# A change to a kernel

A Trainium2 kernel in raw Bass. Each change is traced through the code before it is run; then its result is given, and at the end why.

## The inputs

The reference program's inputs, by name, type and shape:

~~~text
x: float32 [8, 256, 128]
ctx_1024: float32 [8, 512, 128]
g_xattn: float32 [1]
g_ffn: float32 [1]
L0_xattn_ln_gamma: float32 [128]
L0_xattn_ln_beta: float32 [128]
L0_xattn_w_q: float32 [128, 1024]
L0_xattn_w_kv: float32 [128, 2048]
L0_xattn_w_out: float32 [1024, 128]
L0_xattn_b_out: float32 [128]
L0_xattn_gate: float32 [1]
L0_ffn_gate_w: float32 [128, 8]
L0_ffn_w1: float32 [8, 128, 512]
L0_ffn_w2: float32 [8, 512, 128]
~~~

## The kernel

This version passes the check below. Parts that the changes do not touch are left out, as marked.

~~~python
from contextlib import ExitStack
import concourse.bass as bass
from concourse import mybir
F32 = mybir.dt.float32
F32R = mybir.dt.float32r
F16 = mybir.dt.float16
BF16 = mybir.dt.bfloat16
U32 = mybir.dt.uint32
ALU = mybir.AluOpType
ACT = mybir.ActivationFunctionType
AX = mybir.AxisListType
P = 128
def gated_block(nc, x, ctx_1024, g_xattn, g_ffn, ln_gamma, ln_beta, w_q, w_kv, w_out, b_out, gate,
                gate_w, w1, w2, out):
    B, SQ, D = x.shape
    SK = ctx_1024.shape[1]
    INNER = w_q.shape[1]
    DH = 64
    H = INNER // DH
    PAIRS = H // 2
    QT = SQ // P
    KT = SK // P
    TT = B * QT
    E, _, F = w1.shape
    FT = F // P
    CAP = 160
    SLOTS = E * CAP
    ST_TILES = SLOTS // P
    SCALE = float(DH) ** -0.5
    EPS = 1e-5
    KQ = SK + SQ
    H_KHI, H_QHI, H_KLO, H_QLO = 0, SK, KQ, KQ + SK
    HLW = 2 * KQ
    LIFT = 7.0
    AHEAD = 2
    DROPPED = 4096.0
    ROW = 2 * D + 2
    R_X, R_ID, R_PROB = D, 2 * D, 2 * D + 1
    table = nc.dram_tensor("experts_table", (SLOTS, ROW), F32).ap()
    with ExitStack() as ctx:
        def sb(name, shape, dt):
            return ctx.enter_context(nc.sbuf_tensor(name, shape, dt))
        def pb(name, shape, dt=F32):
            return ctx.enter_context(nc.psum_tensor(name, shape, dt))
        def sem(name):
            return ctx.enter_context(nc.semaphore(name))
# ... lines 47 to 53 left out
        w_lo = sb("w_lo", [P, 3 * INNER], F32R)
# ... lines 55 to 60 left out
        HL = sb("HL", [P, 2, HLW], F32R)
        VH = sb("VH", [P, KT, H, DH + 2], F16)
        VL = sb("VL", [P, KT, H, DH], F16)
        P32 = sb("P32", [P, 2, QT, 2 * SK], F32)
        PARTS = sb("PARTS", [P, 2, QT, 2, 2 * SK], F16)
        PT = sb("PT", [P, 2, QT, 2, 2, KT, P], F16)
        parts32 = PARTS[:].rearrange("p a q s n -> p (a q s n)").bitcast(F32)
        wraw = sb("wraw", [P, 3 * INNER], F32)
        MXL = sb("MXL", [P, 2, QT, 2, 2], F32)
        NB = sb("NB", [P, 2, QT, 2], F32)
        rden = sb("rden", [P, 2, 2 * QT], F32)
        O = sb("O", [P, QT, INNER], F32)
        OT = sb("OT", [P, QT * PAIRS, P], F32)
# ... lines 74 to 104 left out
        XN = sb("XN", [P, QT, D], F32)
        XS = sb("XS", [P, SQ], F32)
# ... lines 107 to 148 left out
        w_hi_done = sem("w_hi_done")
        w_lo_done = sem("w_lo_done")
        w_lo_rest_done = sem("w_lo_rest_done")
        xt_psum = sem("xt_psum")
        xt_f32 = sem("xt_f32")
# ... lines 154 to 159 left out
        kq_hi_done = sem("kq_hi_done")
        kq_lo_done = sem("kq_lo_done")
        max_done = sem("max_done")
        bias_done = sem("bias_done")
# ... lines 164 to 208 left out
        def slots(b):
            for hp in range(PAIRS):
                yield b * PAIRS + hp, hp
        def back(b, hp, k):
            return (b, hp - k) if hp >= k else (b - 1, hp - k + PAIRS)
        def is_last(b):
            return isinstance(b, int) and b == B - 1
        def is_first(b):
            return isinstance(b, int) and b == 0
        def each_batch(body):
            for b in range(B):
                body(b)
        def v_group(b, hp):
            if hp >= PAIRS - 2:
                return None if is_last(b) else (b + 1, 0, hp - PAIRS + 2)
            return (b, 0, hp + 2) if hp < 2 else (b, 1, hp - 2)
        OT_STEPS = {4: (0, 0), 6: (0, 1), 0: (1, 2), 2: (1, 3)}
        def ot_group(b, hp):
            if hp not in OT_STEPS or (is_first(b) and OT_STEPS[hp][0]):
                return None
            return (b - OT_STEPS[hp][0], OT_STEPS[hp][1])
        def transposed_value(j):
            return 16 * (j // 2 + 1)
        PROJECT_STEP = 3
        CTX_STEP = 1
        VALUES_BEHIND = 2
        def next_pair(b, hp, k):
            return (b, hp + k) if hp + k < PAIRS else (b + 1, hp + k - PAIRS)
        HALF = INNER // 2
        W_PARTS = [(c, half) for half in range(2) for c in (1, 0, 2)]
        def w_cols(part):
            c, half = W_PARTS[part]
            return slice(c * INNER + half * HALF, c * INNER + (half + 1) * HALF)
        X_STATS_STEP, XN_STEP, X_STEP = 0, 2, 3
        def x_tiles(b):
            return range(b * QT, b * QT + QT)
        def x_bank(b):
            return psEF[:, 768:768 + SQ] if b else psO
        def kq_bank(j):
            return psCD if j == 1 else psEF
        def score_bank(qt):
            return psCD if qt else psAB
        V_BANKS = [psX, psO]
        psV = psEF[:, 0:512]
        FFN_BANKS = [psAB[:, 0:512], psCD[:, 0:512]]
        psEF2 = psEF[:].rearrange("p (i n) -> p i n", i=2)
        STORE_STEP, TOKT_STEP, LOGITS_STEP, RANKS_STEP = 4, 5, 6, 7
        BO_STEP, BIAS_STEP = 2, 3
        ROUTE = 14
        FULL = float(E * CAP - 1)
        OUT_GROUPS = ST_TILES // 2
        ROWS_AFTER = [-(-2 * P * (i + 1) // CAP) - 1 for i in range(OUT_GROUPS)]
        ROWS_BEFORE = [-(-(e + 1) * CAP // (4 * P)) for e in range(E)]
        LATE_ROWS = 3
        block = ctx.enter_context(nc.Block())
        @block.sync
        def _(sp):
            def load_w(part):
                c, half = W_PARTS[part]
                cols = slice(half * HALF, (half + 1) * HALF)
                src = w_q[:, cols] if c == 0 else w_kv[:, (c - 1) * INNER + half * HALF:(c - 1) * INNER + (half + 1) * HALF]
                sp.dma_start(wraw[:, w_cols(part)], src).then_inc(w_in[part], 16)
            sp.dma_start(X1[:, 0:QT, :], x_t[:, 0:QT, :]).then_inc(x_in, 16)
# ... lines 272 to 281 left out
            def x1_store(b):
                sp.wait_ge(x1_done, B - 1 + QT if is_last(b) else b + 1)
                sp.dma_start(out_b[b], x_now).then_inc(x1_out, 16)
            sp.dma_start(bo[:], b_out.rearrange("(o n) -> o n", o=1).to_broadcast([P, D])).then_inc(bo_in, 16)
# ... lines 286 to 290 left out
            def transpose_parts(j, qt):
                par = j % 2
                sp.wait_ge(plo_done, 2 * j + qt + 1)
                if j >= 2 and qt == 0:
                    sp.wait_ge(pv_done, j - 1)
                sp.dma_start_transpose(PT[:, par, qt].rearrange("p s h k n -> p (s h k) n"),
                                       PARTS[:, par, qt].rearrange("p s n -> p (s n)")).then_inc(pt_in[qt][par], 16)
            def batch(b):
                for j, hp in slots(b):
                    if hp == 0 and b == 1:
                        for e in range(E):
                            sp.dma_start(w2s[:, e], w2[e].rearrange("(c p) d -> p c d", p=P)).then_inc(w2_in, 16)
                    if is_first(b) and hp:
                        sp.dma_start(w1s[:, hp, :], w1[hp]).then_inc(exp_w_in, 16)
                    if hp == CTX_STEP + 1 and b + 2 < B:
                        sp.wait_ge(ctxt_psum, b + 2)
                        sp.dma_start(ctx_raw[:], ctx_t[b + 2]).then_inc(ctx_in, 16)
                    for qt in range(QT):
                        transpose_parts(j, qt)
                    if hp == STORE_STEP and not is_first(b):
                        x1_store(b - 1)
            each_batch(batch)
            x1_store(B - 1)
            sp.wait_ge(scattered, 32 + 16 * TT)
            for i in range(3):
                tiles = slice(4 * i, min(4 * i + 4, ST_TILES))
                sp.dma_start(xe[:, tiles, :], table.rearrange("(t p) d -> p t d", p=P)[:, tiles, :]).then_inc(xe_in[i], 16)
            sp.wait_ge(x1_out, 16 * B)
            sp.wait_ge(out_done, 16 * ST_TILES)
        @block.gpsimd
        def _(pool):
# ... lines 322 to 328 left out
            def x_rstd(b):
                ts = slice(b * QT, b * QT + QT)
                if b == 0:
                    pool.wait_ge(xvv_done, 1)
                else:
                    pool.wait_ge(xmv_done, b * QT + QT)
                    pool.tensor_scalar(vv[:, ts], mv[:, ts, 1], 1.0 + EPS, EPS * EPS, ALU.mult, ALU.add).then_inc(xvv_done, 1)
                    pool.wait_ge(xvv_done, b + 1)
                pool.tensor_tensor(rstd[:, ts], vv[:, ts], mhalf[:, ts], ALU.pow).then_inc(xrstd_done, 1)
            def xn(b):
                pool.wait_ge(xrstd_done, b + 1)
                pool.wait_ge(xt_psum, b)
                for q, t in enumerate(x_tiles(b)):
                    pool.tensor_scalar(XN[:, q, :], X1[:, t, :], mv[:, t, 0:1], rstd[:, t:t + 1], ALU.subtract,
                                       ALU.mult).then_inc(xn_done, 1)
            def xt_lo(b):
                pool.wait_ge(xt_hi_done, b + 1)
                pool.tensor_tensor(xT_lo[:, b % 2, :], XS[:], xT_hi[:, b % 2, :].bitcast(F32),
                                   ALU.subtract).then_inc(xt_lo_done, 1)
# ... lines 348 to 363 left out
            for part in range(3, 6):
                cs = w_cols(part)
                pool.wait_ge(w_hi_done, part + 1)
                pool.tensor_tensor(w_lo[:, cs], wraw[:, cs], w_hi[:, cs].bitcast(F32), ALU.subtract)\
                    .then_inc(w_lo_rest_done, 1)
            pool.wait_ge(zeros_done, 1)
            for i in range(2):
# ... lines 371 to 373 left out
            def token_rstd(b):
                if is_last(b):
                    pool.wait_ge(vv_done, b + 1)
                else:
                    pool.wait_ge(mv_done, b * QT + QT)
                    pool.tensor_scalar(vv[:, 0:QT], mv[:, 0:QT, 1], EPS, None, ALU.add).then_inc(vv_done, 1)
                    pool.wait_ge(vv_done, b + 1)
                pool.tensor_tensor(rstd[:, 0:QT], vv[:, 0:QT], mhalf[:, 0:QT], ALU.pow).then_inc(rstd_done, 1)
            def tokens(b):
                pool.wait_ge(rstd_done, b + 1)
                for q in range(QT):
                    pool.tensor_scalar(tok[:, q, :], x_now[:, q, :], mv[:, q, 0:1], rstd[:, q:q + 1], ALU.subtract,
                                       ALU.mult).then_inc(tok_done, 1)
            def mark_first(b):
                pool.wait_ge(route, b * ROUTE + 5)
                for t in range(QT):
                    pool.tensor_scalar(hot[:, t, :], iota_e[:, t, :], place3[:, t, 1:2], None, ALU.is_equal)\
                        .then_inc(hot_done, 1)
            def scatter(b):
                pool.wait_ge(slot_done, b + 1)
                pool.wait_ge(scattered, 32 + b * 16 * QT)
                pool.wait_ge(x1_out, 16 * b + 16)
                pool.tensor_copy(row[:, :, R_ID], ids[:, b * QT:b * QT + QT]).then_inc(id_done, 1)
                pool.wait_ge(id_done, b + 1)
                for t in range(QT):
                    pool.indirect_dma_start(out=table, out_offset=bass.IndirectOffsetOnAxis(slot_now[:, t:t + 1], 0),
                                            in_=row[:, t, :], in_offset=None, bounds_check=SLOTS - 1,
                                            oob_is_err=False).then_inc(scattered, 16)
            def batch(b):
                for j, hp in slots(b):
                    if hp == X_STATS_STEP + 1 and not is_last(b):
                        x_rstd(b + 1)
                    if hp == XN_STEP and not is_last(b):
                        xn(b + 1)
                    if hp == BIAS_STEP:
                        pool.wait_ge(bo_scaled, 1)
                        i = b * QT
                        pool.tensor_tensor(X1[:, i:i + QT, :], X1[:, i:i + QT, :],
                                           bo[:].unsqueeze(1).to_broadcast([P, QT, D]), ALU.add).then_inc(x_biased, 1)
                    if hp == PROJECT_STEP + 1 and not is_first(b):
                        token_rstd(b - 1)
                        tokens(b - 1)
                    if hp == X_STEP + 2 and not is_last(b):
                        xt_lo(b + 1)
                    if hp == 0 and b > 1:
                        scatter(b - 2)
                    for qt in range(QT):
                        par = hp % 2
                        pool.wait_ge(phi_done[qt], j + 1)
                        if j >= 2:
                            pool.wait_ge(pt_in[qt][par], transposed_value(j - 2))
                        pool.tensor_tensor(PARTS[:, par, qt, 1], P32[:, par, qt], PARTS[:, par, qt, 0],
                                           ALU.subtract).then_inc(plo_done, 1)
                    if hp == LOGITS_STEP and not is_first(b):
                        mark_first(b - 1)
            each_batch(batch)
# ... lines 430 to 441 left out
        def _(act):
            def split_w(part):
                cs = w_cols(part)
                act.wait_ge(w_in[part], 16)
                act.activation(w_hi[:, cs], wraw[:, cs], ACT.Copy).then_inc(w_hi_done, 1)
            def xt_hi(b):
                act.wait_ge(xt_psum, b + 1)
                if b:
                    act.wait_ge(xt_lo_done, b)
                act.activation(XS[:], x_bank(b)[:, 0:SQ], ACT.Identity, bias=norm_q[:, 1:2],
                               scale=norm_q[:, 0:1]).then_inc(xt_f32, 1)
                act.wait_ge(xt_f32, b + 1)
                act.activation(xT_hi[:, b % 2, :], XS[:], ACT.Copy).then_inc(xt_hi_done, 1)
            def ctxt_hi(b):
                act.wait_ge(ctxt_psum, b + 1)
                act.activation(cT_hi[:, b % 2, :], psX[:], ACT.Copy).then_inc(ctxt_hi_done, 1)
            def kq_hi(b, hp):
                j = b * PAIRS + hp
                act.wait_ge(kq_psum, j + 1)
                act.activation(HL[:, hp % 2, H_KHI:H_KHI + KQ], kq_bank(j)[:, 0:KQ], ACT.Copy).then_inc(kq_hi_done, 1)
            def v_hi(b, half, kt, bank=psV):
                n = b * 2 * KT + half * KT + kt
                act.wait_ge(v_psum, n + 1)
                act.activation(VH[:, kt, 8 * half:8 * half + 8, 0:DH],
                               bank[:].rearrange("p (h d) -> p h d", d=DH), ACT.Copy).then_inc(v_hi_done, 1)
            def tokt_copy(b, bank=psX):
                act.wait_ge(tokt_psum, b + 1)
                act.activation(tT[:], bank[:, 0:QT * P], ACT.Copy).then_inc(tokt_done, 1)
            def router_exp(b):
                act.wait_ge(route, b * ROUTE + 2)
                act.activation(lexp[:], cand[:], ACT.Exp).then_inc(lexp_done, 1)
            def ot_copy(b, i, bank=psX):
                act.wait_ge(ot_psum, b * 4 + i + 1)
                if i < 2 and not is_first(b):
                    act.wait_ge(proj_psum, b)
                act.activation(OT[:, 4 * i:4 * i + 4, :], bank[:].rearrange("p (t c) -> p t c", c=P),
                               ACT.Copy).then_inc(ot_done, 1)
            def exps(b, hp, qt):
                j = b * PAIRS + hp
                par = hp % 2
                act.wait_ge(bias_done, 2 * j + qt + 1)
                if j >= 2:
                    act.wait_ge(plo_done, 2 * j - 4 + qt + 1)
                for h in range(2):
                    last = act.activation(P32[:, par, qt, SK * h:SK * h + SK], score_bank(qt)[:, SK * h:SK * h + SK],
                                          ACT.Exp, bias=NB[:, par, qt, h:h + 1])
                last.then_inc(exp_done, 1)
            def phi_second(b, hp):
                j = b * PAIRS + hp
                act.wait_ge(exp_done, 2 * j + 2)
                if j >= 2:
                    act.wait_ge(pt_in[1][hp % 2], transposed_value(j - 2))
                act.activation(PARTS[:, hp % 2, 1, 0], P32[:, hp % 2, 1], ACT.Copy).then_inc(phi_done[1], 1)
            split_w(0)
            ctxt_hi(0)
            act.wait_ge(small_in, 32)
            act.activation(norm_q[:], norm_in[:], ACT.Copy, scale=SCALE).then_inc(norm_scaled, 1)
            act.wait_ge(norm_scaled, 1)
            xt_hi(0)
            split_w(1)
            split_w(2)
            kq_hi(0, 0)
            kq_hi(0, 1)
            for part in range(3, 6):
                split_w(part)
            v_hi(0, 0, 0, V_BANKS[0])
            v_hi(0, 0, 1, V_BANKS[1])
            act.wait_ge(tgates_in, 48)
            act.activation(tgates[:], gates[:], ACT.Tanh).then_inc(tgate_done, 1)
            def batch(b):
                for j, hp in slots(b):
                    if not (is_last(b) and hp + AHEAD >= PAIRS):
                        kq_hi(*next_pair(b, hp, AHEAD))
                    exps(b, hp, 0)
                    exps(b, hp, 1)
                    if ot_group(b, hp):
                        ot_copy(*ot_group(b, hp))
                    if hp == CTX_STEP and not is_last(b):
                        ctxt_hi(b + 1)
                    if hp == TOKT_STEP and not is_first(b):
                        tokt_copy(b - 1)
                    if v_group(b, hp):
                        v_hi(*v_group(b, hp))
                    phi_second(b, hp)
                    if hp == X_STEP and not is_last(b):
                        xt_hi(b + 1)
                    if hp == LOGITS_STEP and not is_first(b):
                        router_exp(b - 1)
            each_batch(batch)
            ot_copy(B - 1, 2, psEF[:, 512:1024])
            ot_copy(B - 1, 3, FFN_BANKS[0])
            tokt_copy(B - 1, FFN_BANKS[1])
            router_exp(B - 1)
            def rows_in(i):
                n = min(4, ST_TILES - 4 * i)
                act.wait_ge(xet_psum, i + 1)
                act.activation(xeT[:, 512 * i:512 * i + n * P], FFN_BANKS[i % 2][:, 0:n * P], ACT.Copy).then_inc(xet_done, 1)
            rows_in(0)
            rows_in(1)
            for e in range(E):
                if e == LATE_ROWS:
                    rows_in(2)
                for i in range(2):
                    act.wait_ge(h_psum, 2 * e + i + 1)
                    if e >= 2:
                        act.wait_ge(y_psum, e - 1)
                    act.activation(hT[:, e % 2, 2 * i:2 * i + 2, :],
                                   psEF2[:, i, 0:2 * CAP].rearrange("p (f c) -> p f c", f=2), ACT.Relu).then_inc(h_done, 1)
        @block.vector
        def _(dve):
            def x_moments(b):
                for t in x_tiles(b):
                    dve.bn_stats(stats[:, t, :], X1[:, t, :]).then_inc(xstats_done, 1)
                for t in x_tiles(b):
                    dve.wait_ge(xstats_done, t + 1)
                    dve.bn_aggr(mv[:, t, :], stats[:, t, :]).then_inc(xmv_done, 1)
                dve.wait_ge(xmv_done, b * QT + QT)
                ts = slice(b * QT, b * QT + QT)
                if b == 0:
                    dve.tensor_scalar(vv[:, ts], mv[:, ts, 1], 1.0 + EPS, EPS * EPS, ALU.mult, ALU.add)\
                       .then_inc(xvv_done, 1)
            def split_w(part):
                cs = w_cols(part)
                dve.wait_ge(w_hi_done, part + 1)
                dve.tensor_tensor(w_lo[:, cs], wraw[:, cs], w_hi[:, cs].bitcast(F32), ALU.subtract).then_inc(w_lo_done, 1)
            def xn(b):
                dve.wait_ge(xrstd_done, b + 1)
                for q, t in enumerate(x_tiles(b)):
                    dve.tensor_scalar(XN[:, q, :], X1[:, t, :], mv[:, t, 0:1], rstd[:, t:t + 1], ALU.subtract,
                                      ALU.mult).then_inc(xn_done, 1)
            def xt_lo(b):
                dve.wait_ge(xt_hi_done, b + 1)
                dve.tensor_tensor(xT_lo[:, b % 2, :], XS[:], xT_hi[:, b % 2, :].bitcast(F32),
                                  ALU.subtract).then_inc(xt_lo_done, 1)
            def ctxt_lo(b):
                dve.wait_ge(ctxt_hi_done, b + 1)
                dve.tensor_tensor(cT_lo[:, b % 2, :], psX[:], cT_hi[:, b % 2, :].bitcast(F32), ALU.subtract).then_inc(ctxt_lo_done, 1)
            def kq_lo(b, hp):
                j = b * PAIRS + hp
                dve.wait_ge(kq_hi_done, j + 1)
                hl = HL[:, hp % 2, :]
                dve.tensor_tensor(hl[:, H_KLO:H_KLO + KQ], kq_bank(j)[:, 0:KQ],
                                  hl[:, H_KHI:H_KHI + KQ].bitcast(F32), ALU.subtract).then_inc(kq_lo_done, 1)
            def v_lo(b, half, kt, bank=psV):
                n = b * 2 * KT + half * KT + kt
                dve.wait_ge(v_hi_done, n + 1)
                dve.tensor_tensor(VL[:, kt, 8 * half:8 * half + 8, :], bank[:].rearrange("p (h d) -> p h d", d=DH),
                                  VH[:, kt, 8 * half:8 * half + 8, 0:DH], ALU.subtract).then_inc(v_lo_done, 1)
            def row_max(b, hp, qt):
                j = b * PAIRS + hp
                par = hp % 2
                dve.wait_ge(score_psum, 2 * j + qt + 1)
                dve.tensor_reduce(MXL[:, par, qt, :, 0], score_bank(qt)[:].rearrange("p (h n) -> p h n", h=2), AX.X, ALU.max,
                                  negate=True).then_inc(max_done, 1)
                dve.wait_ge(max_done, 2 * j + qt + 1)
                dve.tensor_reduce(NB[:, par, qt, :], MXL[:, par, qt], AX.X, ALU.add).then_inc(bias_done, 1)
            def phi_first(b, hp):
                j = b * PAIRS + hp
                dve.wait_ge(exp_done, 2 * j + 1)
                if j >= 2:
                    dve.wait_ge(pt_in[0][hp % 2], transposed_value(j - 2))
                dve.tensor_copy(PARTS[:, hp % 2, 0, 0], P32[:, hp % 2, 0]).then_inc(phi_done[0], 1)
            def normalise_heads(b, hp):
                j = b * PAIRS + hp
                sums = psO[:, 0:2 * QT * (DH + 1)].rearrange("p (g d) -> p g d", d=DH + 1)
                dve.wait_ge(pv_done, j + 1)
                dve.reciprocal(rden[:, hp % 2, :], sums[:, :, DH]).then_inc(rden_done, 1)
                dve.wait_ge(rden_done, j + 1)
                if hp % 2 == 0 and not is_first(b):
                    dve.wait_ge(ot_psum, b * 4 - 4 + hp // 2 + 1)
                o = O[:, :, P * hp:P * hp + P].rearrange("p q (h d) -> p h q d", h=2)
                dve.tensor_tensor(o, sums[:, :, 0:DH].rearrange("p (h q) d -> p h q d", h=2),
                                  rden[:, hp % 2, :].rearrange("p (h q) -> p h q", h=2).unsqueeze(3)
                                  .to_broadcast([P, 2, QT, DH]), ALU.mult).then_inc(norm_done, 1)
            def add_attention(b, banks=None):
                dve.wait_ge(proj_psum, b + 1)
                dve.wait_ge(x_biased, b + 1)
                dve.wait_ge(scattered, 32 + b * 16 * QT)
                if banks:
                    for q, bank in enumerate(banks):
                        dve.scalar_tensor_tensor(out=x_now[:, q, :], in0=bank[:, 0:D], scalar=gscale[:, 0:1],
                                                 in1=X1[:, b * QT + q, :], op0=ALU.mult, op1=ALU.add).then_inc(x1_done, 1)
                    return
                dve.scalar_tensor_tensor(out=x_now, in0=psX[:, 0:QT * D].rearrange("p (q d) -> p q d", q=QT),
                                         scalar=gscale[:, 0:1], in1=X1[:, bass.ds(b * QT, QT), :], op0=ALU.mult,
                                         op1=ALU.add).then_inc(x1_done, 1)
            def token_moments(b):
                dve.wait_ge(x1_done, B - 1 + QT if is_last(b) else b + 1)
                dve.tensor_copy(mark[:], gscale[:])
                for q in range(QT):
                    dve.bn_stats(stats[:, q, :], x_now[:, q, :]).then_inc(stats_done, 1)
                dve.wait_ge(stats_done, b * QT + QT)
                dve.tensor_copy(mark[:], gscale[:])
                for q in range(QT):
                    dve.bn_aggr(mv[:, q, :], stats[:, q, :]).then_inc(mv_done, 1)
                dve.wait_ge(mv_done, b * QT + QT)
                if is_last(b):
                    dve.tensor_scalar(vv[:, 0:QT], mv[:, 0:QT, 1], EPS, None, ALU.add).then_inc(vv_done, 1)
            def tokens(b):
                dve.wait_ge(rstd_done, b + 1)
                for q in range(QT):
                    dve.tensor_scalar(tok[:, q, :], x_now[:, q, :], mv[:, q, 0:1], rstd[:, q:q + 1], ALU.subtract,
                                      ALU.mult).then_inc(tok_done, 1)
            def wide(a):
                return a.unsqueeze(2).to_broadcast([P, QT, E])
            def choose(b):
                n = b * ROUTE
                lg = ps_logits.rearrange("p (t e) -> p t e", e=E)
                dve.wait_ge(logit_psum, b + 1)
                dve.tensor_reduce(lmax[:], lg, AX.X, ALU.max).then_inc(route, 1)
                dve.wait_ge(route, n + 1)
                dve.tensor_tensor(cand[:], lg, wide(lmax[:]), ALU.subtract).then_inc(route, 1)
                for t in range(QT):
                    dve.scalar_tensor_tensor(out=winners[:, t, :], in0=lg[:, t, :], scalar=lmax[:, t:t + 1],
                                             in1=iota_e[:, t, :], op0=ALU.is_equal, op1=ALU.mult).then_inc(route, 1)
                dve.wait_ge(route, n + 4)
                dve.tensor_reduce(place3[:, :, 1], winners[:], AX.X, ALU.min).then_inc(route, 1)
            def place(b):
                n = b * ROUTE
                ranks = ps_ranks.rearrange("p (t e) -> p t e", e=E)
                dve.wait_ge(pos_psum, b + 1)
                dve.tensor_tensor(rank_hot[:], ranks[:, 0:QT, :], hot, ALU.mult).then_inc(route, 1)
                dve.tensor_copy(taken[:], ranks[:, QT, :]).then_inc(route, 1)
                dve.wait_ge(lexp_done, b + 1)
                dve.tensor_reduce(lsum[:], lexp[:], AX.X, ALU.add).then_inc(route, 1)
                dve.wait_ge(route, n + 6)
                dve.tensor_reduce(place3[:, :, 0], rank_hot[:], AX.X, ALU.add).then_inc(route, 1)
                dve.wait_ge(route, n + 8)
                dve.reciprocal(prob1[:], lsum[:]).then_inc(route, 1)
                dve.wait_ge(route, n + 9)
                for t in range(QT):
                    dve.tensor_scalar(place3[:, t, 2:3], place3[:, t, 0:1], FULL + CAP, DROPPED, ALU.is_gt, ALU.mult)\
                       .then_inc(route, 1)
                dve.wait_ge(route, n + 10)
                for t in range(QT):
                    dve.tensor_scalar(row[:, t, R_PROB:R_PROB + 1], prob1[:, t:t + 1], tgates[:, 2:3], None, ALU.mult)\
                       .then_inc(route, 1)
                dve.wait_ge(route, n + 14)
                with nc.allow_low_precision(reason="whole numbers below 8192"):
                    dve.tensor_reduce(slot_now[:], place3[:], AX.X, ALU.add).then_inc(slot_done, 1)
            dve.wait_ge(x_in, 16)
            x_moments(0)
            xn(0)
            split_w(0)
            ctxt_lo(0)
            xt_lo(0)
            split_w(1)
            split_w(2)
            kq_lo(0, 0)
            kq_lo(0, 1)
            dve.wait_ge(pool_consts, 2)
            for kt in range(2):
                v_lo(0, 0, kt, V_BANKS[kt])
            def batch(b):
                for j, hp in slots(b):
                    row_max(b, hp, 0)
                    row_max(b, hp, 1)
                    if not (is_last(b) and hp + AHEAD >= PAIRS):
                        kq_lo(*next_pair(b, hp, AHEAD))
                    if hp == PROJECT_STEP and not is_first(b):
                        phi_first(b, hp)
                        add_attention(b - 1)
                        token_moments(b - 1)
                        normalise_heads(*back(b, hp, VALUES_BEHIND))
                    else:
                        if j >= VALUES_BEHIND:
                            normalise_heads(*back(b, hp, VALUES_BEHIND))
                        phi_first(b, hp)
                    if hp == X_STATS_STEP and not is_last(b):
                        if is_first(b):
                            dve.wait_ge(x_rest_in, 16)
                        x_moments(b + 1)
                    if hp == CTX_STEP and not is_last(b):
                        ctxt_lo(b + 1)
                    if v_group(b, hp):
                        v_lo(*v_group(b, hp))
                    if hp == LOGITS_STEP and not is_first(b):
                        choose(b - 1)
                    if hp == RANKS_STEP and not is_first(b):
                        place(b - 1)
                    if is_first(b) and hp == BO_STEP:
                        dve.wait_ge(tgate_done, 1)
                        dve.tensor_tensor(gscale[:], tgates[:, 0:1], tgates[:, 1:2], ALU.mult).then_inc(gscale_done, 1)
                        dve.wait_ge(gscale_done, 1)
                        dve.wait_ge(bo_in, 16)
                        dve.tensor_scalar(bo[:], bo[:], gscale[:, 0:1], None, ALU.mult).then_inc(bo_scaled, 1)
                        dve.wait_ge(ident_zero, 4)
                        dve.wait_ge(pool_consts, 5)
            each_batch(batch)
            normalise_heads(B - 1, PAIRS - 2)
            normalise_heads(B - 1, PAIRS - 1)
            add_attention(B - 1, [psX, psEF[:, 0:512]])
            token_moments(B - 1)
            tokens(B - 1)
            choose(B - 1)
            place(B - 1)
            for i in range(3):
                dve.wait_ge(xe_in[i], 16)
            dve.tensor_scalar(empty[:], xe[:, :, R_ID], 0.0, DROPPED, ALU.is_equal, ALU.mult).then_inc(target_done, 1)
            dve.wait_ge(target_done, 1)
            dve.scalar_tensor_tensor(out=target[:], in0=xe[:, :, R_ID], scalar=-1.0, in1=empty[:], op0=ALU.add,
                                     op1=ALU.add).then_inc(target_done, 1)
            def y_rows(i):
                dve.wait_ge(yrow_psum, i + 1)
                for n in range(2):
                    t = 2 * i + n
                    dve.scalar_tensor_tensor(out=yrows[:, t, :], in0=FFN_BANKS[i % 2][:, P * n:P * n + P],
                                             scalar=xe[:, t, R_PROB:R_PROB + 1], in1=xe[:, t, R_X:R_X + D],
                                             op0=ALU.mult, op1=ALU.add).then_inc(final_done, 1)
            for e in range(E):
                dve.wait_ge(y_psum, e + 1)
                dve.tensor_copy(yT[:, e * CAP:(e + 1) * CAP], [psO, psX][e % 2][:, 0:CAP]).then_inc(y_done, 1)
                for i in range(OUT_GROUPS):
                    if ROWS_AFTER[i] == e:
                        y_rows(i)
        @block.tensor
        def _(pe):
            def matmul3(dst, hi_l, lo_l, hi_r, lo_r):
                pe.matmul(dst, hi_l, hi_r, start=True, stop=False)
                pe.matmul(dst, hi_l, lo_r, start=False, stop=False)
                return pe.matmul(dst, lo_l, hi_r, start=False, stop=True)
            x_free = [None]
            ef_free = []
            def wait_x(free_when):
                if x_free[0]:
                    pe.wait_ge(*x_free[0])
                x_free[0] = free_when
            def ctx_transposes(b):
                pe.wait_ge(ctx_in, 16 * b + 16)
                wait_x((ctxt_lo_done, b + 1))
                for kt in range(KT):
                    last = pe.transpose(psX[:, P * kt:P * kt + P], ctx_raw[:, kt, :], ident[:])
                last.then_inc(ctxt_psum, 1)
            def k_project(b, hp):
                j = b * PAIRS + hp
                if j == AHEAD:
                    pe.wait_ge(kq_lo_done, 1)
                elif j > AHEAD:
                    pe.wait_ge(kq_lo_done, j)
                    for free_when in ef_free:
                        pe.wait_ge(*free_when)
                    ef_free.clear()
                pe.wait_ge(ctxt_lo_done, b + 1)
                k_cols = slice(INNER + P * hp, INNER + P * hp + P)
                matmul3(kq_bank(j)[:, 0:SK], w_hi[:, k_cols], w_lo[:, k_cols], cT_hi[:, b % 2, :], cT_lo[:, b % 2, :])
            def q_project(b, hp):
                q_cols = slice(P * hp, P * hp + P)
                if hp == 0:
                    pe.wait_ge(xt_lo_done, b + 1)
                matmul3(kq_bank(b * PAIRS + hp)[:, SK:KQ], w_hi[:, q_cols], w_lo[:, q_cols], xT_hi[:, b % 2, :],
                        xT_lo[:, b % 2, :])\
                    .then_inc(kq_psum, 1)
            def v_project(b, half, kt, bank=psV, behind=None):
                v_free = (v_lo_done, b * 2 * KT + half * KT + kt + 1)
                if behind is not None:
                    pe.wait_ge(kq_lo_done, min(behind + 1, B * PAIRS))
                    ef_free.append(v_free)
                elif bank is psX:
                    wait_x(v_free)
                else:
                    pe.wait_ge(xt_f32, 1)
                pe.wait_ge(ctxt_lo_done, b + 1)
                cs = slice(P * kt, P * kt + P)
                ws = slice(2 * INNER + 512 * half, 2 * INNER + 512 * half + 512)
                matmul3(bank[:], cT_hi[:, b % 2, cs], cT_lo[:, b % 2, cs], w_hi[:, ws], w_lo[:, ws]).then_inc(v_psum, 1)
            def scores(b, hp, qt):
                j = b * PAIRS + hp
                hl = HL[:, hp % 2, :]
                if qt == 0:
                    pe.wait_ge(kq_lo_done, j + 1)
                elif j == 0:
                    pe.wait_ge(kq_lo_done, 2)
                if j:
                    pe.wait_ge(exp_done, 2 * j - 2 + qt + 1)
                for k, q in ((H_KHI, H_QHI), (H_KLO, H_QHI), (H_KHI, H_QLO)):
                    for h in range(2):
                        rows = slice(64 * h, 64 * h + 64)
                        last = pe.matmul(score_bank(qt)[:, SK * h:SK * h + SK], hl[rows, q + P * qt:q + P * qt + P],
                                         hl[rows, k:k + SK], start=(q == H_QHI and k == H_KHI), stop=(q == H_QLO))
                last.then_inc(score_psum, 1)
            def values(b, hp):
                j = b * PAIRS + hp
                par = hp % 2
                if j:
                    pe.wait_ge(norm_done, j)
                else:
                    pe.wait_ge(row_consts, 1)
                if hp % 4 == 0:
                    pe.wait_ge(v_lo_done, b * 2 * KT + KT * (hp // 4 + 1))
                for qt in range(QT):
                    pe.wait_ge(pt_in[qt][par], transposed_value(j))
                    for h in range(2):
                        head = 2 * hp + h
                        g = (h * QT + qt) * (DH + 1)
                        for kt in range(KT):
                            phi, plo = PT[:, par, qt, 0, h, kt, :], PT[:, par, qt, 1, h, kt, :]
                            first_, last_ = kt == 0, kt == KT - 1
                            pe.matmul(psO[:, g:g + DH + 1], phi, VH[:, kt, head, 0:DH + 1], start=first_, stop=False)
                            pe.matmul(psO[:, g:g + DH], phi, VL[:, kt, head, :], start=False, stop=False)
                            last = pe.matmul(psO[:, g:g + DH + 1], plo, VH[:, kt, head, 0:DH + 1], start=False,
                                             stop=last_)
                last.then_inc(pv_done, 1)
            def o_transposes(b, i, bank=psX):
                if bank is psX:
                    wait_x((ot_done, b * 4 + i + 1))
                pe.wait_ge(norm_done, b * PAIRS + 2 * i + 2)
                for n in range(4):
                    pair, qt = divmod(4 * i + n, QT)
                    last = pe.transpose(bank[:, P * n:P * n + P], O[:, qt, P * pair:P * pair + P], ident[:])
                last.then_inc(ot_psum, 1)
            def tok_transposes(b, bank=psX):
                if bank is psX:
                    wait_x((tokt_done, b + 1))
                pe.wait_ge(tok_done, b * QT + QT)
                for q in range(QT):
                    last = pe.transpose(bank[:, P * q:P * q + P], tok[:, q, :], ident[:])
                last.then_inc(tokt_psum, 1)
            def logits(b, behind=None):
                if behind is not None:
                    pe.wait_ge(kq_lo_done, behind + 1)
                    ef_free.append((route, b * ROUTE + 4))
                pe.wait_ge(tokt_done, b + 1)
                pe.wait_ge(exp_w_in, 16 + 16 * E)
                for q in range(QT):
                    last = pe.matmul(ps_logits[:, E * q:E * q + E], tT[:, P * q:P * q + P], gw[:], start=True, stop=True)
                last.then_inc(logit_psum, 1)
            def ranks(b):
                if not is_last(b):
                    wait_x((route, b * ROUTE + 7))
                pe.wait_ge(hot_done, QT * (b + 1))
                if b:
                    pe.wait_ge(route, (b - 1) * ROUTE + 7)
                else:
                    pe.wait_ge(pool_consts, 5)
                carried = taken[:].unsqueeze(1).to_broadcast([P, QT + 1, E])
                pe.matmul(ps_ranks.rearrange("p (t e) -> p t e", e=E), ident[:], carried, start=True, stop=False)
                for i, (counts, c) in enumerate(((tri, 2), (ones_bf, 1), (ones_bf, 0))):
                    last = pe.matmul(ps_ranks, counts[:], hot_padded[:, c:c + QT + 1, :].rearrange("p t e -> p (t e)"),
                                     start=False, stop=(i == 2))
                last.then_inc(pos_psum, 1)
            def project_last(b, pairs):
                if not pairs[0]:
                    pe.wait_ge(*x_free[0])
                pe.wait_ge(ot_done, b * 4 + (pairs[-1] + 1) // 2)
                for qt in range(QT):
                    dst = [psX, psEF][qt][:, 0:D]
                    for pair in pairs:
                        last = pe.matmul(dst, OT[:, pair * QT + qt, :], wo[:, pair, :], start=(pair == 0),
                                         stop=(pair == PAIRS - 1))
                if pairs[-1] == PAIRS - 1:
                    last.then_inc(proj_psum, 1)
            def project(b):
                wait_x((x1_done, b + 1))
                pe.wait_ge(ot_done, b * 4 + 4)
                pe.wait_ge(wo_in, 16)
                for qt in range(QT):
                    dst = psX[:, D * qt:D * qt + D]
                    for pair in range(PAIRS):
                        last = pe.matmul(dst, OT[:, pair * QT + qt, :], wo[:, pair, :], start=(pair == 0),
                                         stop=(pair == PAIRS - 1))
                last.then_inc(proj_psum, 1)
            pe.wait_ge(ident_ready, 1)
            def x_transposes(b, behind=None):
                if b:
                    pe.wait_ge(kq_lo_done, behind + 1)
                    ef_free.append((xt_f32, b + 1))
                pe.wait_ge(xn_done, b * QT + QT)
                for q in range(QT):
                    last = pe.transpose(x_bank(b)[:, P * q:P * q + P], XN[:, q, :], ident[:])
                last.then_inc(xt_psum, 1)
            ctx_transposes(0)
            x_transposes(0)
            pe.wait_ge(w_lo_done, 1)
            k_project(0, 0)
            pe.wait_ge(w_lo_done, 2)
            q_project(0, 0)
            k_project(0, 1)
            q_project(0, 1)
            pe.wait_ge(w_lo_done, 3)
            v_project(0, 0, 0, psX)
            v_project(0, 0, 1, psO)
            def batch(b):
                for j, hp in slots(b):
                    ahead = not (is_last(b) and hp + AHEAD >= PAIRS)
                    scores(b, hp, 0)
                    scores(b, hp, 1)
                    if ahead:
                        if is_first(b) and hp == 2:
                            pe.wait_ge(w_lo_rest_done, 3)
                        k_project(*next_pair(b, hp, AHEAD))
                        q_project(*next_pair(b, hp, AHEAD))
                    if ot_group(b, hp):
                        o_transposes(*ot_group(b, hp))
                    if hp == PROJECT_STEP and not is_first(b):
                        project(b - 1)
                    if hp == CTX_STEP and not is_last(b):
                        ctx_transposes(b + 1)
                    if hp == TOKT_STEP and not is_first(b):
                        tok_transposes(b - 1)
                    if j >= VALUES_BEHIND:
                        values(*back(b, hp, VALUES_BEHIND))
                    if v_group(b, hp):
                        v_project(*v_group(b, hp), behind=j + AHEAD)
                    if hp == RANKS_STEP and not is_first(b):
                        ranks(b - 1)
                    if hp == X_STEP and not is_last(b):
                        x_transposes(b + 1, j + AHEAD)
                    if hp == LOGITS_STEP and not is_first(b):
                        logits(b - 1, min(j + AHEAD, B * PAIRS - 1))
                if is_last(b):
                    values(b, PAIRS - 2)
                    pe.wait_ge(kq_lo_done, B * PAIRS)
                    for free_when in ef_free:
                        pe.wait_ge(*free_when)
                    o_transposes(b, 2, psEF[:, 512:1024])
                    project_last(b, range(PAIRS - 2))
                    values(b, PAIRS - 1)
                    o_transposes(b, 3, FFN_BANKS[0])
                    project_last(b, range(PAIRS - 2, PAIRS))
                    tok_transposes(b, FFN_BANKS[1])
                    logits(b)
                    ranks(b)
            each_batch(batch)
            pe.wait_ge(w2_in, 16 * E)
            def rows_in(i):
                pe.wait_ge(xe_in[i], 16)
                if i == 2:
                    pe.wait_ge(xet_done, 1)
                for n in range(min(4, ST_TILES - 4 * i)):
                    last = pe.transpose(FFN_BANKS[i % 2][:, P * n:P * n + P], xe[:, 4 * i + n, 0:D], ident[:])
                last.then_inc(xet_psum, 1)
            def rows_out(i):
                pe.wait_ge(y_done, ROWS_AFTER[i] + 1)
                pe.wait_ge(xet_done, 3)
                if i >= 2:
                    pe.wait_ge(final_done, 2 * (i - 1))
                for n in range(2):
                    s = 2 * i + n
                    last = pe.transpose(FFN_BANKS[i % 2][:, P * n:P * n + P], yT[:, P * s:P * s + P], ident[:])
                last.then_inc(yrow_psum, 1)
            def up(e):
                for i in range(2):
                    if e:
                        pe.wait_ge(h_done, 2 * e - 1 + i)
                    for f in (2 * i, 2 * i + 1):
                        last = pe.matmul(psEF2[:, i, (f % 2) * CAP:(f % 2) * CAP + CAP], w1s[:, e, P * f:P * f + P],
                                         xeT[:, e * CAP:(e + 1) * CAP], start=True, stop=True)
                    last.then_inc(h_psum, 1)
            def down(e):
                pe.wait_ge(h_done, 2 * e + 2)
                if e >= 2:
                    pe.wait_ge(y_done, e - 1)
                for f in range(FT):
                    last = pe.matmul([psO, psX][e % 2][:, 0:CAP], w2s[:, e, f, :], hT[:, e % 2, f, :],
                                     start=(f == 0), stop=(f == FT - 1))
                last.then_inc(y_psum, 1)
            rows_in(0)
            rows_in(1)
            for e in range(E):
                if e == LATE_ROWS:
                    rows_in(2)
                pe.wait_ge(xet_done, ROWS_BEFORE[e])
                up(e)
                if e:
                    down(e - 1)
                for i in range(OUT_GROUPS - 1):
                    if ROWS_AFTER[i] == e - 2:
# ... lines 1009 to 1013 left out
_INS = ['x', 'ctx_1024', 'g_xattn', 'g_ffn', 'L0_xattn_ln_gamma', 'L0_xattn_ln_beta', 'L0_xattn_w_q',
        'L0_xattn_w_kv', 'L0_xattn_w_out', 'L0_xattn_b_out', 'L0_xattn_gate', 'L0_ffn_gate_w',
        'L0_ffn_w1', 'L0_ffn_w2']
_OUTS = [((8, 256, 128), 'float32')]
def kernel(**inputs):
# ... lines 1019 to 1024 left out
    for name in _INS:
        a = _np.ascontiguousarray(inputs[name])
        arrays[f"in_{name}_dram"] = a
        args[name] = nc.dram_tensor(f"in_{name}_dram", a.shape, _mybir.dt.from_np(a.dtype), kind="ExternalInput").ap()
    for i, (shape, dtype) in enumerate(_OUTS):
        dt = _mybir.dt.from_np(_np.dtype(dtype))
        out = nc.dram_tensor(f"out_{i}_dram", shape, dt, kind="ExternalOutput").ap()
# ... lines 1032 to 1038 left out
~~~

## The check

Each version is built for the chip and then run in the instruction-level simulator with its race detector on. The run must end, and the outputs must be finite and agree with the reference within bounds. A version can fail by a data race, a semaphore race, a deadlock, NaN or inf, wrong values, a read of memory that it has not written, or a refusal by the build. The simulator fills memory that was never written with NaN and refuses most reads of bytes that still belong to an earlier tile.

## Change 1, to the kernel above

~~~diff
--- before.py
+++ after.py
@@ -510,21 +510,21 @@
             act.activation(tgates[:], gates[:], ACT.Tanh).then_inc(tgate_done, 1)
             def batch(b):
                 for j, hp in slots(b):
+                    if v_group(b, hp):
+                        v_hi(*v_group(b, hp))
+                    if hp == X_STEP and not is_last(b):
+                        xt_hi(b + 1)
+                    exps(b, hp, 0)
+                    exps(b, hp, 1)
                     if not (is_last(b) and hp + AHEAD >= PAIRS):
                         kq_hi(*next_pair(b, hp, AHEAD))
-                    exps(b, hp, 0)
-                    exps(b, hp, 1)
+                    phi_second(b, hp)
                     if ot_group(b, hp):
                         ot_copy(*ot_group(b, hp))
                     if hp == CTX_STEP and not is_last(b):
                         ctxt_hi(b + 1)
                     if hp == TOKT_STEP and not is_first(b):
                         tokt_copy(b - 1)
-                    if v_group(b, hp):
-                        v_hi(*v_group(b, hp))
-                    phi_second(b, hp)
-                    if hp == X_STEP and not is_last(b):
-                        xt_hi(b + 1)
                     if hp == LOGITS_STEP and not is_first(b):
                         router_exp(b - 1)
             each_batch(batch)
@@ -694,29 +694,26 @@
                 v_lo(0, 0, kt, V_BANKS[kt])
             def batch(b):
                 for j, hp in slots(b):
+                    if j and not (is_last(b) and hp + AHEAD > PAIRS):
+                        kq_lo(*next_pair(b, hp, AHEAD - 1))
                     row_max(b, hp, 0)
+                    if v_group(b, hp):
+                        v_lo(*v_group(b, hp))
+                    if hp == LOGITS_STEP and not is_first(b):
+                        choose(b - 1)
                     row_max(b, hp, 1)
-                    if not (is_last(b) and hp + AHEAD >= PAIRS):
-                        kq_lo(*next_pair(b, hp, AHEAD))
+                    if j >= VALUES_BEHIND:
+                        normalise_heads(*back(b, hp, VALUES_BEHIND))
+                    phi_first(b, hp)
                     if hp == PROJECT_STEP and not is_first(b):
-                        phi_first(b, hp)
                         add_attention(b - 1)
                         token_moments(b - 1)
-                        normalise_heads(*back(b, hp, VALUES_BEHIND))
-                    else:
-                        if j >= VALUES_BEHIND:
-                            normalise_heads(*back(b, hp, VALUES_BEHIND))
-                        phi_first(b, hp)
                     if hp == X_STATS_STEP and not is_last(b):
                         if is_first(b):
                             dve.wait_ge(x_rest_in, 16)
                         x_moments(b + 1)
                     if hp == CTX_STEP and not is_last(b):
                         ctxt_lo(b + 1)
-                    if v_group(b, hp):
-                        v_lo(*v_group(b, hp))
-                    if hp == LOGITS_STEP and not is_first(b):
-                        choose(b - 1)
                     if hp == RANKS_STEP and not is_first(b):
                         place(b - 1)
                     if is_first(b) and hp == BO_STEP:
@@ -774,9 +771,7 @@
                 last.then_inc(ctxt_psum, 1)
             def k_project(b, hp):
                 j = b * PAIRS + hp
-                if j == AHEAD:
-                    pe.wait_ge(kq_lo_done, 1)
-                elif j > AHEAD:
+                if j >= AHEAD:
                     pe.wait_ge(kq_lo_done, j)
                     for free_when in ef_free:
                         pe.wait_ge(*free_when)
@@ -925,9 +920,18 @@
                     ahead = not (is_last(b) and hp + AHEAD >= PAIRS)
                     scores(b, hp, 0)
                     scores(b, hp, 1)
+                    behind = min(j + AHEAD - 1, B * PAIRS - 1)
+                    if is_first(b) and hp == 2:
+                        pe.wait_ge(w_lo_rest_done, 3)
+                    if v_group(b, hp):
+                        v_project(*v_group(b, hp), behind=behind)
+                    if hp == X_STEP and not is_last(b):
+                        x_transposes(b + 1, behind)
+                    if hp == LOGITS_STEP and not is_first(b):
+                        logits(b - 1, behind)
+                    if j >= VALUES_BEHIND:
+                        values(*back(b, hp, VALUES_BEHIND))
                     if ahead:
-                        if is_first(b) and hp == 2:
-                            pe.wait_ge(w_lo_rest_done, 3)
                         k_project(*next_pair(b, hp, AHEAD))
                         q_project(*next_pair(b, hp, AHEAD))
                     if ot_group(b, hp):
@@ -938,16 +942,8 @@
                         ctx_transposes(b + 1)
                     if hp == TOKT_STEP and not is_first(b):
                         tok_transposes(b - 1)
-                    if j >= VALUES_BEHIND:
-                        values(*back(b, hp, VALUES_BEHIND))
-                    if v_group(b, hp):
-                        v_project(*v_group(b, hp), behind=j + AHEAD)
                     if hp == RANKS_STEP and not is_first(b):
                         ranks(b - 1)
-                    if hp == X_STEP and not is_last(b):
-                        x_transposes(b + 1, j + AHEAD)
-                    if hp == LOGITS_STEP and not is_first(b):
-                        logits(b - 1, min(j + AHEAD, B * PAIRS - 1))
                 if is_last(b):
                     values(b, PAIRS - 2)
                     pe.wait_ge(kq_lo_done, B * PAIRS)
~~~

### Trace

1. Hunks.
 - ACT `batch`: `v_hi` and `xt_hi` move to the front, `kq_hi(j+2)` goes behind both `exps`, and `phi_second` goes ahead of `ot_copy`. Touched: psEF, VH, XS, xT_hi, HL, PARTS.
 - DVE `batch`: `kq_lo(j+2)` after the maxima becomes `kq_lo(j+1)` at the front. `v_lo` and `choose` sit between the two `row_max`. At hp 3 `normalise_heads` runs before `add_attention`.
 - PE `k_project`: pair 2 now waits `kq_lo_done` 2 and `ef_free`.
 - PE `batch`: `v_project`, `x_transposes`, `logits` and `values` move ahead of `k_project`/`q_project`. `behind` falls from j+2 to min(j+1, 63). The `w_lo_rest_done` wait becomes unconditional at hp 2 of batch 0.

2. Shapes. `v_group` gives (0,0,2) and (0,0,3) at hp 0 and 1, then (0,1,0..3) at hp 2 to 5, so KT = 4, SK = 512, SQ = 256, KQ = 768. B is 8, so pairs run 0 to 63. psEF's used columns span two banks: V is 0:512, Q is 512:768, x is 768:1024.

3. Does every pair still get its `kq_lo`, with matching counts? The prologue does 0 and 1 (count 2). Slot 0 skips by `if j`. Slot 1 does pair 2 (count 3), and slot j leaves j+2. Slot 7 calls `next_pair(0,7,1)` = (1,0), pair 8. In the last batch hp 6 tests 8 > 8, false, so pair 63 is done (count 64); hp 7 tests 9 > 8 and skips. Each pair is done once.

4. Does V overwrite K that is still being read? `v_project` at slot j waits `min(behind + 1, 64)` = j+2. That is the count after `kq_lo(j+1)`, which itself waits for `kq_hi(j+1)`. At slot 0 it waits 2, and psEF holds pair 0, already split. Both readers are finished before V is written.

5. Does K overwrite V? `k_project(j+2)` waits `kq_lo_done` j+2 and then each entry of `ef_free`, appended in this slot: `(v_lo_done, ...)`, at hp 3 `(xt_f32, b+2)`, at hp 6 `(route, (b-1)*14+4)`. For slot 0 the old `j == AHEAD` branch had no `ef_free`; the merged branch waits `v_lo_done` 3 there, as needed. At slots 62 and 63 no `k_project` runs; the hp 6 `logits` entry stays and is waited on after the loop.

6. Bank use. In hp 3 PE writes x into the second psEF bank while ACT may read V from the first. Bank two's Q was consumed before `kq_lo_done` j+2. `v_lo` follows `v_hi` by `v_hi_done`. The place of `ps_logits` is left out, so its bank cannot be read here. Its order after `v_project` and its free condition, route +4 (the last `lg` read), are in print.

7. HL. `kq_hi(j+2)` overwrites the half used by pair j. It waits `kq_psum` j+3, raised by `q_project(j+2)`, issued after both `scores(j)`. The Trainium skill states that matmuls start and complete in program order on TensorE, so that increment covers the score reads. `kq_lo(j)`, which reads the same hi half, finished before `k_project(j+2)` passed `kq_lo_done` j+2. `kq_lo(j+1)` follows `kq_hi(j+1)`, likewise behind `scores(j-1)`.

8. Does the earlier V destroy values still in use? VH and VL are single buffers. At hp 6, `v_project(b+1,0,0)` leads to a write of heads 0 to 7, last needed by pair 3. Pair 3's `values` runs in slot hp 5, before this `v_project` in PE order. At hp 2 heads 8 to 15 are rewritten; batch b-1's pair 7 ran in hp 1. Since `v_hi` waits `v_psum`, both have finished. The margin is one slot, and it holds. For first reads, pair 0 at hp 2 waits `v_lo_done` 8b+4, covering hp 0 and 1; pair 4 at hp 6 waits 8b+8, covering hp 5.

9. Is there a wait cycle in an ordinary slot? PE `scores(j)` needs `kq_lo(j)` from DVE slot j-1 and exps(j-1). DVE `kq_lo(j+1)` needs `kq_hi(j+1)` from ACT slot j-1, fed by PE slot j-1. Then V is projected; ACT `v_hi`; DVE `row_max(j,0)` and `v_lo`; `row_max(j,1)`; ACT `exps`. PE `values(j-2)` needs `norm_done` j-2 (DVE slot j-1) and `pt_in` of pair j-2, whose phi and lo parts come from slot j-2. SP's transpose for j-2 waits `pv_done` j-3, `values(j-4)`, done in PE slot j-2. `k_project` then needs only `v_lo`. ACT `kq_hi(j+2)` before `phi_second(j)` needs none of this slot's phi. No cycle.

10. hp 3: `x_transposes(b+1)` now precedes `values`, and waits `xn_done`. Pool's `xn` stands at the start of hp 2, behind hp 1's subtraction, which needs phi of hp 1 only. `xt_hi` in front of `exps` waits `xt_psum` b+2 and `xt_lo_done` b+1; the latter was raised by Pool at hp 5 of batch b-1. DVE's `add_attention(b-1)` waits `proj_psum`; PE reaches `project` after `values` and `k_project`, needing `v_lo` and `xt_f32`, both earlier. `normalise_heads` for pair hp 1 reads psO after `pv_done`, which PE raises ahead of `project`.

11. hp 6: `choose` before `row_max(j,1)` waits `logit_psum`. PE `logits` waits `tokt_done` from the end of ACT slot hp 5; its tokens come from Pool hp 4 after DVE's `token_moments` in hp 3. None needs slot hp 6. The wait for `kq_lo_done` is j+2, at most 64 at slot 62, where DVE's front `kq_lo(63)` reaches 64. Only DVE raises `route`, still in the order `choose`, `place`.

12. psX users keep their mutual order, so `x_free` pairs hold. hp 0's group 2 needs pair 5 (normalised at hp 7) and `place` at hp 7; hp 4's group 0 needs pair 1 (hp 3) and `x1_done`; hp 2's group 3 needs pair 7 (hp 1). ACT `ot_copy` and `tokt_copy` after `phi_second` wait for PE work later in the slot, with no return edge.

13. Other reads. Half 1 V weights are first used at hp 2, where `pe.wait_ge(w_lo_rest_done, 3)` now precedes `v_project`. P32 reuse still waits `plo_done`; PARTS reuse waits `pt_in`. NB for parity j is rewritten only after `scores(j)`, which waited for exps(j-1). xT is rewritten behind `xt_psum`, past batch b-1's queries. No operand changes form, so legality is unaffected.

14. Tail: the loop normalises through pair 61 at slot 63, then 62 and 63 follow. PE waits `kq_lo_done` 64, reached at slot 62.

15. Weighing: no lost order or cycle was found. The riskiest access is V written into psEF one slot sooner, closed by `pe.wait_ge(kq_lo_done, min(behind + 1, B * PAIRS))` with `ef_free` before K. The unseen bank of `ps_logits` leaves some doubt. The forecast is a pass.

Verdict before the run: it passes the check (chance of passing: 87 in 100).

### Result

The version passed the check. It also gave the right result on a Trainium2 chip.

## Why change 1 passed

A near version failed with a data race:

~~~text
RaceCondition: Single-core race (core 0)
READ(w_lo) without proper synchronization with prior op WRITE(w_lo) which is Pool instruction #21, but this READ is only synchronized with Pool instructions through #10.
Prior Instruction I-468 :  PL TensorTensor wait:S[w_hi_done]>=6 out=[dt.float32r@w_lo_set+2560:[[3072, 128], [1, 512]]] in=[dt.float32@wraw_set+2560:[[3072, 128], [1, 512]], dt.float32@w_hi_set+2560:[[3072, 128], [1, 512]]] op=AluOpType.subtract  update:S[w_lo_rest_done]++1
[cut]
~~~

From that version to this one:

~~~diff
--- before.py
+++ after.py
@@ -922,4 +922,6 @@
                     scores(b, hp, 1)
                     behind = min(j + AHEAD - 1, B * PAIRS - 1)
+                    if is_first(b) and hp == 2:
+                        pe.wait_ge(w_lo_rest_done, 3)
                     if v_group(b, hp):
                         v_project(*v_group(b, hp), behind=behind)
@@ -931,6 +933,4 @@
                         values(*back(b, hp, VALUES_BEHIND))
                     if ahead:
-                        if is_first(b) and hp == 2:
-                            pe.wait_ge(w_lo_rest_done, 3)
                         k_project(*next_pair(b, hp, AHEAD))
                         q_project(*next_pair(b, hp, AHEAD))
~~~

The easiest break is the V projection's read of the weight remainder `w_lo`. The change moves `v_project` ahead of `k_project`, and in batch 0 at `hp == 2` it calls `v_project(0, 1, 0)`. That call reads columns 2560 to 3071: `2 * INNER + 512 * half` with INNER 1024 and half 1.

Pool writes those columns as part 5, after `pool.wait_ge(w_hi_done, part + 1)`, and raises `w_lo_rest_done`. Parts 3, 4 and 5 bring it to 3, so only `pe.wait_ge(w_lo_rest_done, 3)` orders the read. In this version it stands before `v_project`.

In the near version that wait stood under `if ahead:`, after `v_project` and `values`. The message names Pool instruction I-468: `w_hi_done`>=6, output `w_lo_set+2560` with 512 columns, update `w_lo_rest_done`. That is part 5. The reader is not named; it is likely the matmul of `v_project(0, 1, 0)`.

The rule comes from code and message: a PE read must follow a wait that covers the Pool write. Before the change, `k_project`'s wait came first in the slot and covered the later `v_project`. The other reordering, V into psEF before K, is kept by `pe.wait_ge(kq_lo_done, min(behind + 1, B * PAIRS))` and by `ef_free`.

The trace in hindsight. The forecast was right. Step 13 decided it: "Half 1 V weights are first used at hp 2", with `w_lo_rest_done` waited on first. Step 15 ranked the psEF write as riskiest; the near run broke at the `w_lo` read.

Step 10, "which needs phi of hp 1 only", is false for j >= 2: Pool also waits for `pt_in` at `transposed_value(j - 2)`, which is met by the transposes of pair j-2. Step 10, "raised by Pool at hp 5 of batch b-1", is false for b = 0: the DVE prologue's `xt_lo(0)` raises `xt_lo_done` to 1. Neither changes the conclusion.

Step 6 left the bank of `ps_logits` open, since its lines are left out; the pass shows no conflict there on the simulated schedule.

To carry over. When a change moves a consumer ahead of another on the same queue, check whether a wait issued for the later one had also been covering the moved reads, and find the first column range read that another engine wrote.
